# Reordered start-up of the graph phase (first tile's transposed split, weight splits, TensorE waits) and a last expert group finished and scattered in two halves

A Trainium2 kernel in raw Bass, reviewed for correctness before it was run.

## The reference

~~~python
import numpy as np
import jax
import jax.numpy as jnp
def _softmax(x, axis=-1):
    return jax.nn.softmax(x, axis=axis)
def _gelu(x):
    return jax.nn.gelu(x, approximate=True)
def _silu(x):
    return jax.nn.silu(x)
def _sigmoid(x):
    return jax.nn.sigmoid(x)
def _layernorm(x, axis=-1, eps=1e-05):
    m = jnp.mean(x, axis=axis, keepdims=True)
    v = jnp.var(x, axis=axis, keepdims=True)
    return (x - m) / jnp.sqrt(v + eps)
def _scatter_add(tgt, idx, src, axis=0):
    return tgt.at[idx].add(src)
def _segment_sum(src, seg, n):
    return jax.ops.segment_sum(src, seg, n)
kernel_name = 'mk_gps_d1_gnn_r8_09d5c0'
def setup_inputs(seed: int=0):
    np.random.seed(seed)
    _w = jnp.asarray
    def _rec_inputs():
        import jax
        import jax.numpy as jnp
        _gk = jax.random.key(seed)
        x = -0.0003713 + 1 * jax.random.normal(jax.random.fold_in(_gk, 1), (12500, 256), jnp.float32)
        src = jax.random.randint(jax.random.fold_in(_gk, 2), (200000,), 0, 12500, jnp.int32)
        dst = jnp.minimum((12500 * jax.random.uniform(jax.random.fold_in(_gk, 3), (200000,)) ** 2.0).astype(jnp.int32), 99999)
        _o = jnp.argsort(dst, stable=True)
        src = src[_o]
        dst = dst[_o]
        return (x, src, dst)
    x, src, dst = _rec_inputs()
    def _L0_gnn_setup():
        import jax, jax.numpy as jnp
        import numpy as np
        N, IN_CH, HEADS, OUT_CH, E = (6250, 256, 4, 64, 100000)
        key = jax.random.key(seed)
        k1, k2, k3, k4, k5 = jax.random.split(key, 5)
        x = jax.random.normal(k1, (N, IN_CH), dtype=jnp.float32)
        edge_index = jax.random.randint(k2, (2, E), 0, N, dtype=jnp.int64)
        bw = float(np.sqrt(6.0 / (IN_CH + HEADS * OUT_CH)))
        ba = float(np.sqrt(6.0 / (HEADS + OUT_CH)))
        weight = jax.random.uniform(k3, (IN_CH, HEADS * OUT_CH), jnp.float32, -bw, bw)
        attn_l = jax.random.uniform(k4, (HEADS, OUT_CH), jnp.float32, -ba, ba)
        attn_r = jax.random.uniform(k5, (HEADS, OUT_CH), jnp.float32, -ba, ba)
        return {'x': x, 'edge_index': edge_index, 'weight': weight, 'attn_l': attn_l, 'attn_r': attn_r}
    _L0_gnn_all = _L0_gnn_setup()
    _L0_gnn_in = {k: v for k, v in _L0_gnn_all.items() if k in ('weight', 'attn_l', 'attn_r')}
    del _L0_gnn_all
    def _L0_mix_setup():
        import jax, jax.numpy as jnp
        import numpy as np
        NUM_HEADS = 8
        key = jax.random.key(seed)
        ks = jax.random.split(key, 5)
        B, N, C = (8, 2048, 256)
        x = jax.random.normal(ks[0], (B, N, C), dtype=jnp.float32)
        Wq = jax.random.normal(ks[1], (C, C), dtype=jnp.float32) * 0.02
        Wkv = jax.random.normal(ks[2], (2 * C, C), dtype=jnp.float32) * 0.02
        Wproj = jax.random.normal(ks[3], (C, C), dtype=jnp.float32) * 0.02
        bproj = jnp.zeros((C,), dtype=jnp.float32)
        return {'x': x, 'Wq': Wq, 'Wkv': Wkv, 'Wproj': Wproj, 'bproj': bproj}
    _L0_mix_all = _L0_mix_setup()
    _L0_mix_in = {k: v for k, v in _L0_mix_all.items() if k in ('Wq', 'Wkv', 'Wproj', 'bproj')}
    del _L0_mix_all
    def _L0_ffn_setup():
        import math
        import jax, jax.numpy as jnp
        import numpy as np
        CAPACITY_FACTOR = 1.25
        key = jax.random.key(seed)
        ks = jax.random.split(key, 5)
        B, L, D, F, E = (8, 1024, 256, 1024, 8)
        h = jax.random.normal(ks[0], (B, L, D), dtype=jnp.float32)
        gate_w = jax.random.normal(ks[1], (D, E), dtype=jnp.float32) * 0.02
        gate_b = jnp.zeros((E,), dtype=jnp.float32)
        w1 = jax.random.normal(ks[2], (E, D, F), dtype=jnp.float32) * (1.0 / math.sqrt(D))
        b1 = jnp.zeros((E, F), dtype=jnp.float32)
        w2 = jax.random.normal(ks[3], (E, F, D), dtype=jnp.float32) * (1.0 / math.sqrt(F))
        b2 = jnp.zeros((E, D), dtype=jnp.float32)
        return {'h': h, 'gate_w': gate_w, 'gate_b': gate_b, 'w1': w1, 'b1': b1, 'w2': w2, 'b2': b2}
    _L0_ffn_all = _L0_ffn_setup()
    _L0_ffn_in = {k: v for k, v in _L0_ffn_all.items() if k in ('gate_w', 'gate_b', 'w1', 'b1', 'w2', 'b2')}
    del _L0_ffn_all
    return {'x': x, 'src': src, 'dst': dst, 'L0_gnn_weight': _L0_gnn_in['weight'], 'L0_gnn_attn_l': _L0_gnn_in['attn_l'], 'L0_gnn_attn_r': _L0_gnn_in['attn_r'], 'L0_mix_Wq': _L0_mix_in['Wq'], 'L0_mix_Wkv': _L0_mix_in['Wkv'], 'L0_mix_Wproj': _L0_mix_in['Wproj'], 'L0_mix_bproj': _L0_mix_in['bproj'], 'L0_ffn_gate_w': _L0_ffn_in['gate_w'], 'L0_ffn_gate_b': _L0_ffn_in['gate_b'], 'L0_ffn_w1': _L0_ffn_in['w1'], 'L0_ffn_b1': _L0_ffn_in['b1'], 'L0_ffn_w2': _L0_ffn_in['w2'], 'L0_ffn_b2': _L0_ffn_in['b2']}
def reference(x, src, dst, L0_gnn_weight, L0_gnn_attn_l, L0_gnn_attn_r, L0_mix_Wq, L0_mix_Wkv, L0_mix_Wproj, L0_mix_bproj, L0_ffn_gate_w, L0_ffn_gate_b, L0_ffn_w1, L0_ffn_b1, L0_ffn_w2, L0_ffn_b2):
    import jax
    import jax.numpy as jnp
    def _L0_gnn_ref(x, edge_index, weight, attn_l, attn_r):
        import jax, jax.numpy as jnp
        import numpy as np
        N, IN_CH, HEADS, OUT_CH, E = (6250, 256, 4, 64, 100000)
        heads, out_ch = attn_l.shape
        n = x.shape[0]
        xt = jnp.matmul(x, weight).reshape(-1, heads, out_ch)
        row, col = (edge_index[0], edge_index[1])
        alpha_l = jnp.einsum('ehd,hd->eh', xt[row], attn_l)
        alpha_r = jnp.einsum('ehd,hd->eh', xt[col], attn_r)
        alpha = jax.nn.softmax(jax.nn.leaky_relu(alpha_l + alpha_r, 0.01), axis=1)
        tmp = jnp.einsum('nh,nhd->nd', alpha[:n], xt[col[:n]])
        out = jnp.broadcast_to(tmp[:, None, :], (n, heads, out_ch))
        return out.reshape(n, heads * out_ch)
    def _L0_mix_ref(x, Wq, Wkv, Wproj, bproj):
        import jax, jax.numpy as jnp
        import numpy as np
        NUM_HEADS = 8
        B, N, C = x.shape
        h = NUM_HEADS
        d = C // h
        q = jnp.einsum('bnc,oc->bno', x, Wq).reshape(B, N, h, d).transpose(0, 2, 1, 3)
        kv = jnp.einsum('bnc,oc->bno', x, Wkv).reshape(B, N, 2, h, d)
        k = kv[:, :, 0].transpose(0, 2, 1, 3)
        v = kv[:, :, 1].transpose(0, 2, 1, 3)
        q = jax.nn.elu(q) + 1.0
        k = jax.nn.elu(k) + 1.0
        k_sum = k.sum(axis=2)
        D_inv = 1.0 / jnp.maximum(jnp.einsum('bhnd,bhd->bhn', q, k_sum), 1e-06)
        context = jnp.einsum('bhnd,bhne->bhde', k, v)
        attn = jnp.einsum('bhnd,bhde->bhne', q, context) * D_inv[..., None]
        out = attn.transpose(0, 2, 1, 3).reshape(B, N, C)
        out = jnp.einsum('bnc,oc->bno', out, Wproj) + bproj
        return out
    def _L0_ffn_ref(h, gate_w, gate_b, w1, b1, w2, b2):
        import math
        import jax, jax.numpy as jnp
        import numpy as np
        CAPACITY_FACTOR = 1.25
        B, L, D = h.shape
        E = gate_w.shape[1]
        T = B * L
        C = max(1, math.ceil(CAPACITY_FACTOR * T / E))
        x = h.reshape(T, D)
        logits = x @ gate_w + gate_b
        probs = jax.nn.softmax(logits, axis=-1)
        idx = jnp.argmax(probs, axis=-1)
        prb = jnp.take_along_axis(probs, idx[:, None], axis=1)[:, 0]
        one_hot = jax.nn.one_hot(idx, E, dtype=jnp.float32)
        pos = (jnp.cumsum(one_hot, axis=0) * one_hot).sum(-1).astype(jnp.int32) - 1
        kept = pos < C
        pos_safe = jnp.where(kept, pos, C)
        buf = jnp.zeros((E, C, D), dtype=h.dtype).at[idx, pos_safe].set(x, mode='drop')
        hmid = jax.nn.relu(jnp.einsum('ecd,edf->ecf', buf, w1) + b1[:, None, :])
        ybuf = jnp.einsum('ecf,efd->ecd', hmid, w2) + b2[:, None, :]
        pos_g = jnp.minimum(pos, C - 1)
        y_tok = ybuf[idx, pos_g] * (prb * kept)[:, None]
        y = y_tok.reshape(B, L, D)
        y = jnp.nan_to_num(y, nan=0.0, posinf=10000.0, neginf=-10000.0)
        return y
    edge_index = jnp.stack([src, dst])
    xn = _layernorm(x, axis=-1)
    x = x + _L0_gnn_ref(xn, edge_index, L0_gnn_weight, L0_gnn_attn_l, L0_gnn_attn_r) + _L0_mix_ref(xn[None], L0_mix_Wq, L0_mix_Wkv, L0_mix_Wproj, L0_mix_bproj)[0]
    x = x + _L0_ffn_ref(_layernorm(x, axis=-1)[None], L0_ffn_gate_w, L0_ffn_gate_b, L0_ffn_w1, L0_ffn_b1, L0_ffn_w2, L0_ffn_b2)[0]
    return x
_drawn_inputs = setup_inputs
def setup_inputs(seed=0):
    import zlib
    import numpy as np
    out = dict(_drawn_inputs(seed))
    spreads = {'L0_mix_bproj': (0.0, 0.1),
     'L0_ffn_gate_b': (0.0, 0.1),
     'L0_ffn_b1': (0.0, 0.734),
     'L0_ffn_b2': (0.0, 0.52)}
    factors = {'L0_mix_Wq': 8.0, 'L0_mix_Wkv': 8.0, 'L0_mix_Wproj': 8.0}
    for name, (base, spread) in spreads.items():
        noise = np.random.default_rng([zlib.crc32(name.encode()), seed]).standard_normal(out[name].shape)
        drawn = base * np.exp(spread * noise) if base else spread * noise
        out[name] = jnp.asarray(drawn.astype(out[name].dtype))
    for name, factor in factors.items():
        out[name] = (out[name] * factor).astype(out[name].dtype)
    return out
~~~

## The kernel before

This version passed the check below.

Parts that the change does not touch are left out, as marked.

~~~python
import math
from contextlib import ExitStack
import concourse.bass as bass
from concourse import mybir
ALU = mybir.AluOpType
ACT = mybir.ActivationFunctionType
F32 = mybir.dt.float32
F32R = mybir.dt.float32r
BF16 = mybir.dt.bfloat16
I32 = mybir.dt.int32
AX = mybir.AxisListType
P = 128
EPS = 1e-5
BIG = 1000000.0
ROUND = 12582912.0
def passed(eng, sem):
    eng.sem_inc(sem)
def split_dma(eng, out, in_, parts, sem):
    even = parts // 16 * 16
    eng.dma_start(out[0:even], in_[0:even]).then_inc(sem, 16)
    eng.dma_start(out[even:parts], in_[even:parts]).then_inc(sem, 16)
def over_tiles(eng, step, n):
# ... lines 23 to 28 left out
def gps_layer(nc, x, src, dst, gnn_w, attn_l, attn_r, wq, wkv, wproj, bproj,
              gate_w, gate_b, w1, b1, w2, b2, out):
    N, D = x.shape
    H, DH = attn_l.shape
    E, _, F = w1.shape
    QH = 8
    QD = D // QH
    KC = D // P
    T, J = 125, 4
    TS = T * J
    NS = N // TS
    assert NS * TS == N and NS % 2 == 1
    CAP = -(-5 * N // (4 * E))
    T3 = 124
    TS3 = T3 * J
    ST = -(-CAP // TS3)
    ROWS = ST * TS3
    NF = F // P
    HW = DH + E
    TW = H * HW + H
    XW = TW + H + E
    MW = D + E
    GW = D + 2
    table = nc.dram_tensor("graph_table", [N, TW], F32, kind="Internal").ap()
    table_l = nc.dram_tensor("alpha_l_table", [N, H], F32, kind="Internal").ap()
    NB = E * ROWS // T3
    base = ExitStack()
    def sb_in(stack, name, shape, dt=F32):
        return stack.enter_context(nc.sbuf_tensor(name, shape, dt))
    def ps_in(stack, name, shape):
        return stack.enter_context(nc.psum_tensor(name, shape, F32))
    def sem_in(stack, name):
        return stack.enter_context(nc.semaphore(name))
# ... lines 62 to 68 left out
    with base:
# ... lines 70 to 103 left out
        with ExitStack() as ph, nc.Block() as block:
# ... lines 105 to 228 left out
            @block.gpsimd
            def _(pool):
                nc.gpsimd.memset(ident[:, :], 0.0).then_inc(s_ident0, 1)
                pool.wait_ge(s_ident0, 1)
                nc.gpsimd.affine_select(out=ident[:, :], in_=ident[:, :], compare_op=ALU.not_equal, fill=1.0,
                                        base=0, pattern=[[-1, P]], channel_multiplier=1).then_inc(s_ident1, 1)
                nc.gpsimd.memset(whole, 1.0)
                nc.gpsimd.memset(g_pair, 0.0).then_inc(s_prep_set, 1)
                def rstd_of(s):
                    pool.wait_ge(s_aggr, J * (s + 1))
                    pool.wait_ge(s_xn_ready, s)
                    passed(pool, s_pool_passed)
                    nc.gpsimd.tensor_scalar(rstd[:, :], mv[:, :, 1], EPS, None, ALU.add).then_inc(s_var_ready, 1)
                    pool.wait_ge(s_var_ready, s + 1)
                    nc.gpsimd.tensor_tensor(rstd[:, :], rstd[:, :], mhalf[0:T, :], ALU.pow).then_inc(s_rstd_ready, 1)
                nc.gpsimd.memset(mhalf[:, :], -0.5).then_inc(s_mhalf_set, 1)
                pool.wait_ge(s_mhalf_set, 1)
                rstd_of(0)
                nc.gpsimd.memset(spread_at[:, :, :, :], 0.0)
# ... lines 248 to 255 left out
                rstd_of(1)
                pool.wait_ge(s_later_set, 1)
                nc.gpsimd.affine_select(out=ident_x[:, :], in_=ident_x[:, :], compare_op=ALU.not_equal, fill=1.0,
                                        base=0, pattern=[[-1, T]], channel_multiplier=1).then_inc(s_later_set, 1)
# ... lines 260 to 266 left out
                nc.gpsimd.iota(desc[:, :, :], [[0, J], [-1, E]], base=E, channel_multiplier=0,
                               allow_small_or_imprecise_dtypes=True)
                pool.wait_ge(s_later_set, 2)
                nc.gpsimd.affine_select(out=ident_x[:, :], in_=ident_x[:, :], compare_op=ALU.is_gt, fill=1.0,
                                        base=T, pattern=[[0, T]], channel_multiplier=-1)
# ... lines 272 to 280 left out
                nc.gpsimd.iota(base_b[:, :], [[0, J], [P * T3, E]], base=0, channel_multiplier=0,
                               allow_small_or_imprecise_dtypes=True)
                for j in range(J):
                    for c in range(KC):
                        at = spread_at[:, j, c, :].rearrange("p (h d) -> p h d", d=QD)
                        nc.gpsimd.affine_select(out=at, in_=at, compare_op=ALU.not_equal, fill=1.0,
                                                base=-(j * QH + c * (QH // KC)),
                                                pattern=[[-1, QH // KC], [0, QD]], channel_multiplier=1)
                with pool.Fori(3, NS) as s:
                    rstd_of(s)
            @block.scalar
            def _(act):
                def xn_high(s, par):
                    act.wait_ge(s_xn_ready, s + 1)
                    act.activation(xn_hi[:, par, :, 0:D], xn[:, :, :], ACT.Copy).then_inc(s_xnhi_ready, 1)
                act.wait_ge(s_const1, 1)
                xn_high(0, 0)
                for n, o in enumerate((wq_hi, wk_hi, wv_t, wp_t)):
                    act.wait_ge(s_w_t, n + 1)
                    act.activation(o[:, :, 0:D], psR[n][:, :].rearrange("p (c o) -> p c o", c=KC), ACT.Copy)\
                       .then_inc(s_wsplit, 1)
                act.wait_ge(s_prep_mm, 1)
                act.activation(wg_t, psG[1][:, :].rearrange("p (c o) -> p c o", c=KC), ACT.Copy).then_inc(s_wgt, 1)
                act.wait_ge(s_wa, 4)
                act.wait_ge(s_prep, 6)
                act.activation(wx_hi[:, :, :], wx_f[:, :, :], ACT.Copy).then_inc(s_wsplit, 1)
                def step(s, par, h, last):
                    act.wait_ge(s_t_done, s + 1)
                    for c in range(KC):
                        act.activation(xt_hi[:, c, :], psT[c][:, 0:TS], ACT.Copy).then_inc(s_hit_done, 1)
                    for c in range(KC):
                        act.wait_ge(s_q_mm, KC * s + c + 1)
                        act.wait_ge(s_q_done, KC * s)
                        act.activation(eq[:, c, :], psR[c][:, 0:TS], ACT.Exp).then_inc(s_eq_exp, 1)
                    for n in range(2):
                        act.wait_ge(s_k_mm, 2 * s + n + 1)
                        act.wait_ge(s_k_done, 2 * s)
                        act.activation(ek[:, n, :, :], psR[2 + n][0:T, :].rearrange("p (j o) -> p j o", j=2),
                                       ACT.Exp).then_inc(s_ek_exp, 1)
                    for n in range(2):
                        act.wait_ge(s_k_done, 2 * s + n + 1)
                        act.wait_ge(s_g_done, s)
                        act.activation(k_hi[:, 2 * n:2 * n + 2, :], kf[:, n, :, :], ACT.Copy).then_inc(s_khi_done, 1)
                    if not last:
                        act.wait_ge(s_g_done, s)
                        xn_high(s + 1, 1 - par)
                    for j in range(J):
                        act.wait_ge(s_xt_mm, J * s + j + 1)
                        if j == 0:
                            act.wait_ge(tab_out[par], 48 * h)
                            if not (isinstance(s, int) and s < 2):
                                act.wait_ge(s_xl_done, s - 1)
                        act.activation(tab_sb[:, par, j, :], psR[j][0:T, 0:XW], ACT.Copy).then_inc(s_tab_ready, 1)
                over_tiles(act, step, NS)
            @block.vector
            def _(dve):
# ... lines 337 to 350 left out
                def norm(s, par):
                    dve.wait_ge(s_rstd_ready, s + 1)
                    dve.wait_ge(s_t_done, s)
                    dve.wait_ge(s_xnhi_ready, s)
                    nc.vector.scalar_tensor_tensor(std1[:, par, :], mv[:, :, 1], EPS, rstd[:, :], ALU.add, ALU.mult)\
# ... lines 356 to 360 left out
                def xn_low(s, par):
                    dve.wait_ge(s_xnhi_ready, s + 1)
                    nc.vector.tensor_tensor(xn_lo[:, par, :, 0:D], xn[:, :, :],
                                            xn_hi[:, par, :, 0:D].bitcast(F32), ALU.subtract).then_inc(s_xnlo_ready, 1)
                def x_logits(s, par):
                    dve.wait_ge(s_std1, s + 1)
                    dve.wait_ge(s_tab_ready, J * (s + 1))
                    nc.vector.tensor_tensor(xl_all[:, bass.ds(s, 1), :, :].rearrange("p a j e -> p (a j) e"),
                                            tab_sb[:, par, :, TW + H:XW], wide(std1[:, par, :], E), ALU.mult)\
                      .then_inc(s_xl_done, 1)
                dve.wait_ge(s_ident1, 1)
                nc.vector.tensor_reduce(by_d, ident[:, :].rearrange("p (a d) -> p d a", d=DH), axis=AX.X, op=ALU.add)\
                  .then_inc(s_prep, 1)
                dve.wait_ge(s_prep, 1)
                nc.vector.tensor_copy(same_d.rearrange("p (a d) -> p a d", d=DH),
                                      by_d.rearrange("p (a d) -> p a d", a=1).broadcast_to([P, P // DH, DH]))\
                  .then_inc(s_prep, 1)
                stats(0, 0, 0)
                norm(0, 0)
                xn_low(0, 0)
                dve.wait_ge(s_w_in, 16 * 8)
                dve.wait_ge(s_prep_mm, 1)
                nc.vector.scalar_tensor_tensor(gwc[:, :, :], psG[0][:, 0:E].rearrange("p (a e) -> p a e", a=1)
                                               .broadcast_to([P, KC, E]), -1.0 / D, gate_in, ALU.mult, ALU.add)\
                  .then_inc(s_prep, 1)
                for c in range(KC):
                    ins = nc.vector.tensor_copy(wx_f[:, c, 0:H * HW].rearrange("p (h w) -> p h w", h=H)[:, :, 0:DH],
                                                wg_raw[:, c, :].rearrange("p (h d) -> p h d", h=H))
                dve.wait_ge(s_prep, 3)
                nc.vector.tensor_copy(wx_f[:, :, TW + H:XW], gwc[:, :, :])
                dve.wait_ge(s_prep_mm, 2)
                nc.vector.tensor_copy(wp_t[:, :, D:MW], psG[0][:, 2 * E:4 * E].rearrange("p (c e) -> p c e", c=KC))
                dve.wait_ge(s_prep_set, 1)
                for n in range(P // DH):
                    ins = nc.vector.tensor_copy(g_pair[n * DH:(n + 1) * DH, n * E:(n + 1) * E],
                                                psG[0][n * DH:(n + 1) * DH, E:2 * E])
                ins.then_inc(s_prep, 1)
                for n in range(2):
                    dve.wait_ge(s_wa, 2 * n)
                    nc.vector.tensor_tensor(wprod[:, :, :], wg_raw,
                                            attn_bc[:, n:n + 1, :].broadcast_to([P, KC, D]), ALU.mult).then_inc(s_wa, 1)
                    dve.wait_ge(s_wa, 2 * n + 1)
                    nc.vector.tensor_reduce(wx_f[:, :, H * HW + n * H:H * HW + (n + 1) * H],
                                            wprod[:, :, :].rearrange("p c (h d) -> p c h d", h=H),
                                            axis=AX.X, op=ALU.add).then_inc(s_wa, 1)
                dve.wait_ge(s_prep_mm, 3)
                for c in range(KC):
                    nc.vector.tensor_copy(wx_f[:, c, 0:H * HW].rearrange("p (h w) -> p h w", h=H)[:, :, DH:HW],
                                          psG[0][:, 32 + c * H * E:32 + (c + 1) * H * E].rearrange("p (h e) -> p h e", h=H))\
                      .then_inc(s_prep, 1)
                for n, (hi, lo) in enumerate(((wq_hi, wq_lo), (wk_hi, wk_lo))):
                    dve.wait_ge(s_wsplit, n + 1)
                    nc.vector.tensor_tensor(lo[:, :, :], psR[n][:, :].rearrange("p (c o) -> p c o", c=KC),
                                            hi[:, :, :].bitcast(F32), ALU.subtract).then_inc(s_wsplit_lo, 1)
                dve.wait_ge(s_wsplit, 5)
                nc.vector.tensor_tensor(wx_lo[:, :, :], wx_f[:, :, :], wx_hi[:, :, :].bitcast(F32),
                                        ALU.subtract).then_inc(s_wsplit_lo, 1)
                def step(s, par, h, last):
                    for c in range(KC):
                        dve.wait_ge(s_hit_done, KC * s + c + 1)
                        nc.vector.tensor_tensor(xt_lo[:, c, :], psT[c][:, 0:TS], xt_hi[:, c, :].bitcast(F32),
                                                ALU.subtract).then_inc(s_lot_done, 1)
                    if not (isinstance(s, int) and s == 0):
                        x_logits(s - 1, 1 - par)
                    if not last:
                        stats(s + 1, 1 - par, h + par)
                    for c in range(KC):
                        dve.wait_ge(s_eq_exp, KC * s + c + 1)
                        nc.vector.tensor_scalar(eq[:, c, :], eq[:, c, :], 1.0, None, ALU.min).then_inc(s_eq_min, 1)
                        dve.wait_ge(s_eq_min, KC * s + c + 1)
                        nc.vector.scalar_tensor_tensor(q_all[:, c, bass.ds(s * TS, TS)], psR[c][:, 0:TS], 1.0,
                                                       eq[:, c, :], ALU.add, ALU.max).then_inc(s_q_done, 1)
                    for n in range(2):
                        dve.wait_ge(s_ek_exp, 2 * s + n + 1)
                        nc.vector.tensor_scalar(ek[:, n, :, :], ek[:, n, :, :], 1.0, None, ALU.min).then_inc(s_ek_min, 1)
                        dve.wait_ge(s_ek_min, 2 * s + n + 1)
                        dve.wait_ge(s_khi_done, 2 * s)
                        dve.wait_ge(s_klo_done, 2 * s)
                        nc.vector.scalar_tensor_tensor(kf[:, n, :, :],
                                                       psR[2 + n][0:T, :].rearrange("p (j o) -> p j o", j=2), 1.0,
                                                       ek[:, n, :, :], ALU.add, ALU.max).then_inc(s_k_done, 1)
                    if not last:
                        norm(s + 1, 1 - par)
                    for n in range(2):
                        dve.wait_ge(s_khi_done, 2 * s + n + 1)
                        nc.vector.tensor_tensor(k_lo[:, 2 * n:2 * n + 2, :], kf[:, n, :, :],
                                                k_hi[:, 2 * n:2 * n + 2, :].bitcast(F32),
                                                ALU.subtract).then_inc(s_klo_done, 1)
                    if not last:
                        dve.wait_ge(s_g_done, s)
# ... lines 451 to 457 left out
            def _(pe):
                pe.wait_ge(s_ident1, 1)
                def transposes(s):
                    pe.wait_ge(s_xn_ready, s + 1)
                    pe.wait_ge(s_hit_done, KC * s)
                    pe.wait_ge(s_lot_done, KC * s)
                    for c in range(KC):
                        for j in range(J):
                            ins = nc.tensor.transpose(psT[c][:, j * T:(j + 1) * T], xn[:, j, c * P:(c + 1) * P],
                                                      ident[0:T, 0:T])
                    ins.then_inc(s_t_done, 1)
                transposes(0)
                pe.wait_ge(s_w_in, 16 * 8)
# ... lines 471 to 485 left out
                for c in range(KC):
                    nc.tensor.matmul(psG[0][:, E:2 * E], same_d, gwc[:, c, :], start=c == 0, stop=c == KC - 1)
                for ic in range(KC):
                    for oc in range(KC):
                        ins = nc.tensor.matmul(psG[0][:, (2 + ic) * E:(3 + ic) * E], wqkvp[:, 3, oc, ic * P:ic * P + P],
                                               gwc[:, oc, :], start=oc == 0, stop=oc == KC - 1)
                ins.then_inc(s_prep_mm, 1)
                pe.wait_ge(s_prep, 4)
                pe.wait_ge(s_wgt, 1)
                for ic in range(KC):
                    for oc in range(KC):
                        at = 32 + ic * H * E + oc * 2 * E
                        ins = nc.tensor.matmul(psG[0][:, at:at + 2 * E], wg_t[:, oc, ic * P:ic * P + P], g_pair,
                                               start=True, stop=True)
                ins.then_inc(s_prep_mm, 1)
                pe.wait_ge(s_wsplit, 5)
                pe.wait_ge(s_wsplit_lo, 3)
                def step(s, par, h, last):
                    first = isinstance(s, int) and s == 0
                    pe.wait_ge(s_hit_done, KC * (s + 1))
                    pe.wait_ge(s_lot_done, KC * (s + 1))
                    pe.wait_ge(s_tab_ready, J * s)
                    for c in range(KC):
                        n = 0
                        for wgt, xt in ((wq_hi, xt_hi), (wq_lo, xt_hi), (wq_hi, xt_lo)):
                            for kc in range(KC):
                                ins = nc.tensor.matmul(psR[c][:, 0:TS], wgt[:, kc, c * P:(c + 1) * P], xt[:, kc, :],
                                                       start=n == 0, stop=n == 3 * KC - 1)
                                n += 1
                        ins.then_inc(s_q_mm, 1)
                    for j in range(J):
                        n = 0
                        for xt, wgt in ((xt_hi, wk_hi), (xt_hi, wk_lo), (xt_lo, wk_hi)):
                            for kc in range(KC):
                                ins = nc.tensor.matmul(psR[2 + j // 2][0:T, (j % 2) * D:(j % 2 + 1) * D],
                                                       xt[:, kc, j * T:(j + 1) * T], wgt[:, kc, :],
                                                       start=n == 0, stop=n == 3 * KC - 1)
                                n += 1
                        if j % 2:
                            ins.then_inc(s_k_mm, 1)
                    for j in range(J):
                        if j < KC:
                            pe.wait_ge(s_q_done, KC * s + j + 1)
                        else:
                            pe.wait_ge(s_k_done, 2 * s + j - KC + 1)
                        n = 0
                        for xt, wgt in ((xt_hi, wx_hi), (xt_hi, wx_lo), (xt_lo, wx_hi)):
                            for kc in range(KC):
                                ins = nc.tensor.matmul(psR[j][0:T, 0:XW], xt[:, kc, j * T:(j + 1) * T], wgt[:, kc, :],
                                                       start=n == 0, stop=n == 3 * KC - 1)
                                n += 1
                        ins.then_inc(s_xt_mm, 1)
                    if not last:
                        transposes(s + 1)
                    pe.wait_ge(s_khi_done, 2 * (s + 1))
                    pe.wait_ge(s_klo_done, 2 * (s + 1))
# ... lines 542 to 551 left out
        with ExitStack() as ph, nc.Block() as block:
            def sb2(name, shape, dt=F32):
                return sb_in(ph, name, shape, dt)
            HJ = J * QH
# ... lines 556 to 656 left out
            NATT, NPR, NLG, NROUTE, NPLACE, NAWAY = 7, 3, 3, 11, 4, 9
# ... lines 658 to 704 left out
            @block.gpsimd
            def _(pool):
                def gather(s, par, n):
                    pool.wait_ge(idx_in[par], 16 * n)
                    passed(pool, s_pool_passed)
                    for n, (to, of) in enumerate(((gl, table_l), (gx, table))):
# ... lines 711 to 715 left out
                gather(1, 1, 1)
                pool.wait_ge(s_bg_done, 2)
                for s in range(2):
                    nc.gpsimd.tensor_copy(x_sb[0:T, s, :, D:MW], xl_all[:, s, :, :]).then_inc(s_xl, 1)
                def step(s, par, h, ahead):
                    if ahead > 1:
                        pool.wait_ge(s_pr, NPR * s + 1)
                        gather(s + 2, par, h + 2)
                over_steps(pool, step)
                pool.wait_ge(s_qp_done, KC * (NS - 3))
                nc.gpsimd.memset(q_all[0:T3, 0, KC * F + NF * D + E * D + P:KC * F + NF * D + E * D + P + ST * J * D], 0.0)
            @block.scalar
            def _(act):
                act.preload_act_table_set("natural_log_exp_and_others")
                for c in range(KC):
                    act.wait_ge(s_gt_mm, KC)
                    act.activation(gt_sb[:, c, :], psB[c][:, 0:D], ACT.Copy).then_inc(s_gt_sb_done, 1)
                def inverse_t(s):
                    act.wait_ge(s_inv_mm, s + 1)
                    act.wait_ge(s_b_mm, KC * s)
                    act.activation(inv_t[:, :], inv_at, ACT.Copy).then_inc(s_inv_t, 1)
                def q_copy(s):
                    act.wait_ge(s_d_mm, s)
                    act.activation(q_cur[:, :, :], q_all[:, :, bass.ds(s * TS, TS)], ACT.Copy).then_inc(s_q_cur, 1)
                def hots(s, j):
                    act.activation(at_row[:, j, :], away[:, j, 0:T3], ACT.Relu, bias=1.0, scale=-1.0)\
# ... lines 742 to 1105 left out
        with ExitStack() as ph, nc.Block() as block:
# ... lines 1107 to 1119 left out
            NG = E * ST
# ... lines 1121 to 1193 left out
            LAG = 3
# ... lines 1195 to 1207 left out
            def _(sp):
# ... lines 1209 to 1219 left out
                over_experts(sp, body)
                sp.wait_ge(sc[0], 16 * J * (NG // 2))
                sp.wait_ge(sc[1], 16 * J * (NG // 2))
            @block.gpsimd
            def _(pool):
                def gather(g, slot):
                    if isinstance(g, int) and g < ST:
                        at = row_at[:, J * g:J * (g + 1)]
                    else:
                        at = from_i[:, slot, :]
                        pool.wait_ge(s_o_ready, g - ST + 1)
                        nc.gpsimd.tensor_copy(at, row_at[:, bass.ds(J * g, J)]).then_inc(s_from, 1)
                        pool.wait_ge(s_from, g - ST + 1)
                        passed(pool, s_pool_passed)
                    for j in range(J):
                        pool.indirect_dma_start(out=xr[:, slot, j, :], out_offset=None, in_=out,
                                                in_offset=bass.IndirectOffsetOnAxis(ap=at[:, j:j + 1], axis=0),
                                                bounds_check=N - 1, oob_is_err=False).then_inc(xr_in[slot], 16)
                def scatter(n, par, used):
                    pool.wait_ge(sc[par], 16 * J * used)
                    nc.gpsimd.tensor_copy(to_i[:, par, :], row_at[:, bass.ds(J * (n - 1), J)]).then_inc(s_to, 1)
                    pool.wait_ge(s_to, n)
                    pool.wait_ge(s_o_ready, n)
                    passed(pool, s_pool_passed)
                    for j in range(J):
                        pool.indirect_dma_start(out=out, in_=o_sb[:, par, j, :], in_offset=None,
                                                out_offset=bass.IndirectOffsetOnAxis(ap=to_i[:, par, j:j + 1], axis=0),
                                                bounds_check=N - 1, oob_is_err=False).then_inc(sc[par], 16)
                for g in range(ST):
                    gather(g, g)
                def body(e, last):
                    for st in range(ST):
                        if not is_first(e, st):
                            scatter(ST * e + st, 1 - st % 2, e * (ST // 2) + (st - 1) // 2)
                            if not (last and st > 0):
                                gather(ST * e + st + ST - 1, (st - 1) % ST)
                over_experts(pool, body)
                scatter(NG, 1, NG // 2 - 1)
            @block.scalar
            def _(act):
                def split_w1(f, n):
                    loaded(act, n)
                    act.activation(w1_hi[:, :, f * P:(f + 1) * P], w1_raw[:, :, f * P:(f + 1) * P], ACT.Copy)\
                       .then_inc(s_w1hi, 1)
                def split_w2(f, n):
                    loaded(act, n)
                    act.activation(w2_hi[:, f, :], w2_raw[:, f, :], ACT.Copy).then_inc(s_w2hi, 1)
                def root(g):
                    act.wait_ge(s_aggr, J * (g + 1))
                    act.wait_ge(s_rstd_ready, g)
                    act.activation(std[:, :], mv[:, :, 1], ACT.Sqrt, bias=eps_c[0:T3, :]).then_inc(s_std_ready, 1)
                def normal(g, slot):
                    act.wait_ge(s_nmr_ready, g + 1)
                    act.wait_ge(s_t_done, g)
                    for j in range(J):
                        ins = act.activation(xn3[:, j, :], xr[:, slot, j, :], ACT.Identity, bias=nmr[:, j:j + 1],
                                             scale=rstd[:, j:j + 1])
                    ins.then_inc(s_xn_ready, 1)
                def high_t(g, par):
                    act.wait_ge(s_t_done, g + 1)
                    for c in range(KC):
                        act.activation(xt_hi[:, par, c, :], psX[c][:, 0:TS3], ACT.Copy).then_inc(s_hit, 1)
                act.wait_ge(s_eps_set, 1)
                for f in range(NF):
                    split_w1(f, 1)
                act.wait_ge(s_b1_t, 1)
                act.activation(b1_sb[:, :], psY[0][0][:, 0:E * NF], ACT.Copy).then_inc(s_b1_set, 1)
                root(0)
                normal(0, 0)
                high_t(0, 0)
                act.wait_ge(s_b1_set, 1)
                def times_prob(n, pair):
                    if pair == 0:
                        act.wait_ge(s_yp_done, n - 1)
                        act.wait_ge(s_limits_done, 2 * (n - 1))
                        act.wait_ge(s_fin_done, n - 1)
                    act.wait_ge(s_yb_done, 2 * (n - 1) + pair + 1)
                    for j in range(2 * pair, 2 * pair + 2):
                        ins = act.activation(ys[:, j, :], yb[:, j, :], ACT.Copy, scale=prob[:, bass.ds(J * (n - 1) + j, 1)])
                    ins.then_inc(s_ys_done, 1)
                def body(e, last):
                    for st in range(ST):
                        g, par = ST * e + st, st % 2
                        end = last and st == ST - 1
                        for f in range(NF):
# ... lines 1305 to 1309 left out
                            act.activation(h_hi[:, f % 4, :], psH[f % 2][:, 0:TS3], ACT.Relu,
                                           bias=b1_sb[:, bass.ds(e * NF + f, 1)]).then_inc(s_hhi_ready, 1)
                            act.activation(hf[:, f % 4, :], psH[f % 2][:, 0:TS3], ACT.Relu,
                                           bias=b1_sb[:, bass.ds(e * NF + f, 1)]).then_inc(s_hf_ready, 1)
                            if is_first(e, st):
                                split_w2(f, 1)
# ... lines 1316 to 1335 left out
            def _(dve):
                nc.vector.memset(eps_c[:, :], EPS).then_inc(s_eps_set, 1)
                def split_w1(f, n):
                    dve.wait_ge(s_w1hi, NF * (n - 1) + f + 1)
                    nc.vector.tensor_tensor(w1_lo[:, :, f * P:(f + 1) * P], w1_raw[:, :, f * P:(f + 1) * P],
                                            w1_hi[:, :, f * P:(f + 1) * P].bitcast(F32), ALU.subtract).then_inc(s_w1lo, 1)
                def split_w2(f, n):
                    dve.wait_ge(s_w2hi, NF * (n - 1) + f + 1)
                    nc.vector.tensor_tensor(w2_lo[:, f, :], w2_raw[:, f, :], w2_hi[:, f, :].bitcast(F32),
                                            ALU.subtract).then_inc(s_w2lo, 1)
                def stats(g, slot, n):
                    dve.wait_ge(xr_in[slot], 16 * J * n)
                    for j in range(J):
                        nc.vector.bn_stats(st6[:, j, :], xr[:, slot, j, :]).then_inc(s_stats, 1)
                    dve.wait_ge(s_xn_ready, g)
                    dve.wait_ge(s_stats, J * (g + 1))
# ... lines 1352 to 1360 left out
                def low_t(g, par):
                    for c in range(KC):
                        dve.wait_ge(s_hit, KC * g + c + 1)
                        nc.vector.tensor_tensor(xt_lo[:, par, c, :], psX[c][:, 0:TS3], xt_hi[:, par, c, :].bitcast(F32),
                                                ALU.subtract).then_inc(s_lot, 1)
                for f in range(NF):
                    split_w1(f, 1)
# ... lines 1368 to 1371 left out
                dve.wait_ge(s_b1_set, 1)
                def limits(n):
                    dve.wait_ge(s_ys_done, 2 * n)
                    nc.vector.tensor_scalar(top[:, :, :], ys[:, :, :], 1e4, 1e4, ALU.is_ge, ALU.mult)\
                      .then_inc(s_limits_done, 1)
                    nc.vector.tensor_scalar(bottom[:, :, :], ys[:, :, :], -1e4, 1e4, ALU.is_le, ALU.mult)\
                      .then_inc(s_limits_done, 1)
                def finite(n):
                    nc.vector.tensor_scalar(fin[:, :, :], ys[:, :, :], 0.0, 0.0, ALU.mult, ALU.is_equal)\
                      .then_inc(s_fin_done, 1)
                    dve.wait_ge(s_limits_done, 2 * n)
                    dve.wait_ge(s_o_ready, n - 1)
                    nc.vector.tensor_tensor(yc[:, :, :], top[:, :, :], bottom[:, :, :], ALU.subtract).then_inc(s_yz_done, 1)
                def keep_finite(n):
                    dve.wait_ge(s_yz_done, n)
                    dve.wait_ge(s_fin_done, n)
                    passed(dve, s_dve_passed)
                    nc.vector.copy_predicated(yc[:, :, :], fin[:, :, :], ys[:, :, :]).then_inc(s_yp_done, 1)
                def sums(n, par, slot, used):
                    dve.wait_ge(sc[par], 16 * J * used)
                    dve.wait_ge(s_yp_done, n)
                    nc.vector.tensor_tensor(o_sb[:, par, :, :], yc[:, :, :], xr[:, slot, :, :], ALU.add)\
                      .then_inc(s_o_ready, 1)
                def with_bias(n, par, e):
                    dve.wait_ge(s_ys_done, 2 * (n - 1))
                    dve.wait_ge(s_w2_mm, NF * n)
                    for pair in range(2):
                        nc.vector.tensor_tensor(yb[:, 2 * pair:2 * pair + 2, :],
                                                psY[par][pair][0:T3, :].rearrange("p (j d) -> p j d", j=2),
                                                b2_bc[:, bass.ds(e, 1), :].broadcast_to([T3, 2, D]),
                                                ALU.add).then_inc(s_yb_done, 1)
                def body(e, last):
                    for st in range(ST):
# ... lines 1405 to 1407 left out
                        for f in range(NF):
# ... lines 1409 to 1414 left out
                            nc.vector.tensor_tensor(h_lo[:, f % 4, :], hf[:, f % 4, :], h_hi[:, f % 4, :].bitcast(F32),
                                                    ALU.subtract).then_inc(s_hlo_ready, 1)
                            if is_first(e, st):
                                split_w2(f, 1)
# ... lines 1419 to 1425 left out
                                finite(g)
                            if f == 6 and not end:
                                low_t(g + 1, 1 - par)
                            if f == 6 and after:
                                keep_finite(g)
                            if f == 7 and after:
                                sums(g, 1 - par, (st - 1) % ST, e * (ST // 2) + (st - 1) // 2)
                            if st == ST - 1 and not last:
                                split_w1(f, e + 2)
                                if f >= LAG:
                                    split_w2(f - LAG, e + 2)
                            if st == 0 and f < LAG and not is_first(e, 0):
                                split_w2(NF - LAG + f, e + 1)
                over_experts(dve, body)
                with_bias(NG, 1, E - 1)
                limits(NG)
                finite(NG)
                keep_finite(NG)
                sums(NG, 1, ST - 1, NG // 2 - 1)
            @block.tensor
            def _(pe):
                def transposes(g):
                    pe.wait_ge(s_xn_ready, g + 1)
                    pe.wait_ge(s_hit, KC * g)
                    pe.wait_ge(s_lot, KC * g)
                    for c in range(KC):
                        for j in range(J):
                            ins = nc.tensor.transpose(psX[c][:, j * T3:(j + 1) * T3], xn3[:, j, c * P:(c + 1) * P],
                                                      ident[0:T3, 0:T3])
                    ins.then_inc(s_t_done, 1)
                pe.wait_ge(s_first_in, 80)
                nc.tensor.transpose(psY[0][0][:, 0:E * NF], b1_rows[:, :], ident[0:E * NF, 0:E * NF]).then_inc(s_b1_t, 1)
                transposes(0)
                pe.wait_ge(s_b1_set, 1)
# ... lines 1460 to 1505 left out
_INS = ["x", "src", "dst", "L0_gnn_weight", "L0_gnn_attn_l", "L0_gnn_attn_r", "L0_mix_Wq", "L0_mix_Wkv",
        "L0_mix_Wproj", "L0_mix_bproj", "L0_ffn_gate_w", "L0_ffn_gate_b", "L0_ffn_w1", "L0_ffn_b1",
        "L0_ffn_w2", "L0_ffn_b2"]
def kernel(**inputs):
# ... lines 1510 to 1515 left out
    for name in _INS:
        a = _np.ascontiguousarray(inputs[name])
        arrays[f"in_{name}"] = a
        args.append(nc.dram_tensor(f"in_{name}", a.shape, _mybir.dt.from_np(a.dtype), kind="ExternalInput").ap())
    out = nc.dram_tensor("out_0", arrays["in_x"].shape, _mybir.dt.float32, kind="ExternalOutput").ap()
# ... lines 1521 to 1524 left out
~~~

## The change

The start of the first phase is meant to overlap better. The high and low split of the first transposed tile and the low parts of the query and key weights are computed while the remaining weight preparation is still under way, and TensorE starts each group of matmuls as soon as the operands of that group exist. At the end of the expert phase the last group is finished in two pairs of row blocks, so the scatter of the first pair runs while VectorE works on the second. No arithmetic changes.

~~~diff
--- before.py
+++ after.py
@@ -292,10 +292,15 @@
             def _(act):
                 def xn_high(s, par):
                     act.wait_ge(s_xn_ready, s + 1)
                     act.activation(xn_hi[:, par, :, 0:D], xn[:, :, :], ACT.Copy).then_inc(s_xnhi_ready, 1)
+                def xt_high(s):
+                    act.wait_ge(s_t_done, s + 1)
+                    for c in range(KC):
+                        act.activation(xt_hi[:, c, :], psT[c][:, 0:TS], ACT.Copy).then_inc(s_hit_done, 1)
                 act.wait_ge(s_const1, 1)
                 xn_high(0, 0)
+                xt_high(0)
                 for n, o in enumerate((wq_hi, wk_hi, wv_t, wp_t)):
                     act.wait_ge(s_w_t, n + 1)
                     act.activation(o[:, :, 0:D], psR[n][:, :].rearrange("p (c o) -> p c o", c=KC), ACT.Copy)\
                        .then_inc(s_wsplit, 1)
@@ -304,11 +309,10 @@
                 act.wait_ge(s_wa, 4)
                 act.wait_ge(s_prep, 6)
                 act.activation(wx_hi[:, :, :], wx_f[:, :, :], ACT.Copy).then_inc(s_wsplit, 1)
                 def step(s, par, h, last):
-                    act.wait_ge(s_t_done, s + 1)
-                    for c in range(KC):
-                        act.activation(xt_hi[:, c, :], psT[c][:, 0:TS], ACT.Copy).then_inc(s_hit_done, 1)
+                    if not (isinstance(s, int) and s == 0):
+                        xt_high(s)
                     for c in range(KC):
                         act.wait_ge(s_q_mm, KC * s + c + 1)
                         act.wait_ge(s_q_done, KC * s)
                         act.activation(eq[:, c, :], psR[c][:, 0:TS], ACT.Exp).then_inc(s_eq_exp, 1)
@@ -374,11 +378,21 @@
                 dve.wait_ge(s_prep, 1)
                 nc.vector.tensor_copy(same_d.rearrange("p (a d) -> p a d", d=DH),
                                       by_d.rearrange("p (a d) -> p a d", a=1).broadcast_to([P, P // DH, DH]))\
                   .then_inc(s_prep, 1)
+                def xt_low(s):
+                    for c in range(KC):
+                        dve.wait_ge(s_hit_done, KC * s + c + 1)
+                        nc.vector.tensor_tensor(xt_lo[:, c, :], psT[c][:, 0:TS], xt_hi[:, c, :].bitcast(F32),
+                                                ALU.subtract).then_inc(s_lot_done, 1)
                 stats(0, 0, 0)
                 norm(0, 0)
                 xn_low(0, 0)
+                xt_low(0)
+                for n, (hi, lo) in enumerate(((wq_hi, wq_lo), (wk_hi, wk_lo))):
+                    dve.wait_ge(s_wsplit, n + 1)
+                    nc.vector.tensor_tensor(lo[:, :, :], psR[n][:, :].rearrange("p (c o) -> p c o", c=KC),
+                                            hi[:, :, :].bitcast(F32), ALU.subtract).then_inc(s_wsplit_lo, 1)
                 dve.wait_ge(s_w_in, 16 * 8)
                 dve.wait_ge(s_prep_mm, 1)
                 nc.vector.scalar_tensor_tensor(gwc[:, :, :], psG[0][:, 0:E].rearrange("p (a e) -> p a e", a=1)
                                                .broadcast_to([P, KC, E]), -1.0 / D, gate_in, ALU.mult, ALU.add)\
@@ -407,21 +421,14 @@
                 for c in range(KC):
                     nc.vector.tensor_copy(wx_f[:, c, 0:H * HW].rearrange("p (h w) -> p h w", h=H)[:, :, DH:HW],
                                           psG[0][:, 32 + c * H * E:32 + (c + 1) * H * E].rearrange("p (h e) -> p h e", h=H))\
                       .then_inc(s_prep, 1)
-                for n, (hi, lo) in enumerate(((wq_hi, wq_lo), (wk_hi, wk_lo))):
-                    dve.wait_ge(s_wsplit, n + 1)
-                    nc.vector.tensor_tensor(lo[:, :, :], psR[n][:, :].rearrange("p (c o) -> p c o", c=KC),
-                                            hi[:, :, :].bitcast(F32), ALU.subtract).then_inc(s_wsplit_lo, 1)
                 dve.wait_ge(s_wsplit, 5)
                 nc.vector.tensor_tensor(wx_lo[:, :, :], wx_f[:, :, :], wx_hi[:, :, :].bitcast(F32),
                                         ALU.subtract).then_inc(s_wsplit_lo, 1)
                 def step(s, par, h, last):
-                    for c in range(KC):
-                        dve.wait_ge(s_hit_done, KC * s + c + 1)
-                        nc.vector.tensor_tensor(xt_lo[:, c, :], psT[c][:, 0:TS], xt_hi[:, c, :].bitcast(F32),
-                                                ALU.subtract).then_inc(s_lot_done, 1)
                     if not (isinstance(s, int) and s == 0):
+                        xt_low(s)
                         x_logits(s - 1, 1 - par)
                     if not last:
                         stats(s + 1, 1 - par, h + par)
                     for c in range(KC):
@@ -497,23 +504,26 @@
                         at = 32 + ic * H * E + oc * 2 * E
                         ins = nc.tensor.matmul(psG[0][:, at:at + 2 * E], wg_t[:, oc, ic * P:ic * P + P], g_pair,
                                                start=True, stop=True)
                 ins.then_inc(s_prep_mm, 1)
-                pe.wait_ge(s_wsplit, 5)
-                pe.wait_ge(s_wsplit_lo, 3)
                 def step(s, par, h, last):
                     first = isinstance(s, int) and s == 0
                     pe.wait_ge(s_hit_done, KC * (s + 1))
                     pe.wait_ge(s_lot_done, KC * (s + 1))
                     pe.wait_ge(s_tab_ready, J * s)
+                    if first:
+                        pe.wait_ge(s_wsplit, 2)
+                        pe.wait_ge(s_wsplit_lo, 2)
                     for c in range(KC):
                         n = 0
                         for wgt, xt in ((wq_hi, xt_hi), (wq_lo, xt_hi), (wq_hi, xt_lo)):
                             for kc in range(KC):
                                 ins = nc.tensor.matmul(psR[c][:, 0:TS], wgt[:, kc, c * P:(c + 1) * P], xt[:, kc, :],
                                                        start=n == 0, stop=n == 3 * KC - 1)
                                 n += 1
                         ins.then_inc(s_q_mm, 1)
+                    if first:
+                        pe.wait_ge(s_wsplit, 4)
                     for j in range(J):
                         n = 0
                         for xt, wgt in ((xt_hi, wk_hi), (xt_hi, wk_lo), (xt_lo, wk_hi)):
                             for kc in range(KC):
@@ -522,8 +532,11 @@
                                                        start=n == 0, stop=n == 3 * KC - 1)
                                 n += 1
                         if j % 2:
                             ins.then_inc(s_k_mm, 1)
+                    if first:
+                        pe.wait_ge(s_wsplit, 5)
+                        pe.wait_ge(s_wsplit_lo, 3)
                     for j in range(J):
                         if j < KC:
                             pe.wait_ge(s_q_done, KC * s + j + 1)
                         else:
@@ -1253,9 +1266,18 @@
                             scatter(ST * e + st, 1 - st % 2, e * (ST // 2) + (st - 1) // 2)
                             if not (last and st > 0):
                                 gather(ST * e + st + ST - 1, (st - 1) % ST)
                 over_experts(pool, body)
-                scatter(NG, 1, NG // 2 - 1)
+                pool.wait_ge(sc[1], 16 * J * (NG // 2 - 1))
+                nc.gpsimd.tensor_copy(to_i[:, 1, :], row_at[:, J * (NG - 1):J * NG]).then_inc(s_to, 1)
+                pool.wait_ge(s_to, NG)
+                for pair in range(2):
+                    pool.wait_ge(s_o_ready, NG + pair)
+                    passed(pool, s_pool_passed)
+                    for j in range(2 * pair, 2 * pair + 2):
+                        pool.indirect_dma_start(out=out, in_=o_sb[:, 1, j, :], in_offset=None,
+                                                out_offset=bass.IndirectOffsetOnAxis(ap=to_i[:, 1, j:j + 1], axis=0),
+                                                bounds_check=N - 1, oob_is_err=False).then_inc(sc[1], 16)
             @block.scalar
             def _(act):
                 def split_w1(f, n):
                     loaded(act, n)
@@ -1437,12 +1459,29 @@
                             if st == 0 and f < LAG and not is_first(e, 0):
                                 split_w2(NF - LAG + f, e + 1)
                 over_experts(dve, body)
                 with_bias(NG, 1, E - 1)
-                limits(NG)
-                finite(NG)
-                keep_finite(NG)
-                sums(NG, 1, ST - 1, NG // 2 - 1)
+                dve.wait_ge(sc[1], 16 * J * (NG // 2 - 1))
+                for pair in range(2):
+                    half = slice(2 * pair, 2 * pair + 2)
+                    dve.wait_ge(s_ys_done, 2 * (NG - 1) + pair + 1)
+                    nc.vector.tensor_scalar(top[:, half, :], ys[:, half, :], 1e4, 1e4, ALU.is_ge, ALU.mult)\
+                      .then_inc(s_limits_done, 1)
+                    nc.vector.tensor_scalar(bottom[:, half, :], ys[:, half, :], -1e4, 1e4, ALU.is_le, ALU.mult)\
+                      .then_inc(s_limits_done, 1)
+                    nc.vector.tensor_scalar(fin[:, half, :], ys[:, half, :], 0.0, 0.0, ALU.mult, ALU.is_equal)\
+                      .then_inc(s_fin_done, 1)
+                    dve.wait_ge(s_limits_done, 2 * (NG + pair))
+                    dve.wait_ge(s_o_ready, NG - 1)
+                    nc.vector.tensor_tensor(yc[:, half, :], top[:, half, :], bottom[:, half, :], ALU.subtract)\
+                      .then_inc(s_yz_done, 1)
+                    dve.wait_ge(s_yz_done, NG + pair)
+                    dve.wait_ge(s_fin_done, NG + pair)
+                    passed(dve, s_dve_passed)
+                    nc.vector.copy_predicated(yc[:, half, :], fin[:, half, :], ys[:, half, :]).then_inc(s_yp_done, 1)
+                    dve.wait_ge(s_yp_done, NG + pair)
+                    nc.vector.tensor_tensor(o_sb[:, 1, half, :], yc[:, half, :], xr[:, ST - 1, half, :], ALU.add)\
+                      .then_inc(s_o_ready, 1)
             @block.tensor
             def _(pe):
                 def transposes(g):
                     pe.wait_ge(s_xn_ready, g + 1)
~~~

## The check

The check is the build for the chip, then a run in the instruction-level simulator with its race detector on. The run must end, and the outputs must be finite and agree with the reference within bounds. The ways it can end:

A. it passes
B. a data race: two accesses to the same memory (SBUF, PSUM or DRAM) that nothing orders, a PSUM bank conflict among them
C. a semaphore race: a wait that different increments can meet, or an increment or clear that is not ordered with a wait and can change what the wait sees
D. deadlock or hang: instructions wait on each other for ever, whether the build finds the cycle, the simulator stops, or the run times out
E. NaN or inf turns up in an output or on the way
F. wrong values: finite, but they differ from the reference by more than the check allows
G. a read of memory that was never written or still holds another tile's data, or an access out of bounds
H. the build refuses the kernel: no space, an operand or instruction that the hardware rules do not allow, or a check of the builder such as low-precision accumulation
I. the chip stops the program with an error

## The review, before the run

**PSUM banks psR at start-up (highest risk).** The single barrier `s_wsplit, 5` / `s_wsplit_lo, 3` is now three waits.
- The q matmuls overwrite psR[0] and psR[1], which held transposed wq and wk. Their readers are ScalarE (`s_wsplit` 1, 2) and VectorE's low split (`s_wsplit_lo` 1, 2). `pe.wait_ge(s_wsplit, 2)` and `pe.wait_ge(s_wsplit_lo, 2)` cover both readers and the operands wq_hi and wq_lo.
- The k matmuls overwrite psR[2] and psR[3], read only by the ScalarE copies to wv_t and wp_t. `pe.wait_ge(s_wsplit, 4)` covers them; wk_hi and wk_lo are already covered.
- The wx matmuls need wx_hi (5) and wx_lo (3), and both waits stand before them.
- One engine increments each semaphore, in program order, so each threshold names one event.

The Trainium skill's PSUM page says two engines on one bank and quadrant collide even for reads. VectorE reads psR[n] only after ScalarE's increment n+1, when ScalarE has moved to another bank.

**psG.** VectorE's last read of psG[0] precedes wx_lo in its stream, and ScalarE's read of psG[1] precedes wx_hi. The accumulating matmuls gated by `s_khi_done` and `s_klo_done` still come after both waits.

**xt_hi, xt_lo, psT.** `xt_high(0)` waits `s_t_done` 1, and `xt_low(0)` waits `s_hit_done` 1 and 2. Step 0 skips both, so each semaphore still gains KC=2 per tile. `transposes(1)` still needs 2 of each. For s>0, `s_t_done` s+1 follows all matmuls of step s-1 that read xt_hi, so overwriting xt_hi is ordered.

**Deadlock at start-up.** ScalarE now blocks on `transposes(0)`, which needs only the identity and xn. VectorE needs `s_wsplit` 2 before gwc, hence `s_w_t` 2. This closes a cycle only if TensorE waits for gwc (`s_prep` 3) before the wq/wk transposes. Those lines are not shown, but gwc's first use is the `same_d` matmul directly after them, so the wait almost certainly stands last.

**Hidden aliases (least trust).** `whole`, `same_d`, `g_pair`, `wg_t` and `wg_raw` look like views of larger storage.
- A view inside xt_hi or xt_lo would now be overwritten early.
- ScalarE's first write of `eq` may now overlap VectorE's wx_lo, so wx_f inside `eq` would race.
- wx_f is indexed like a tensor of its own, and the views fit best in q_all, whose first write still follows wx_lo on VectorE. No shown line suggests the bad case.

**Tail counts.** ST=4, NG=32, J=4. After the loop `s_limits_done`=62, and `s_fin_done`, `s_yz_done`, `s_yp_done` and `s_o_ready` are each 31.
- Pair 0 waits `s_ys_done` 63, limits 64, yz/fin/yp 32, and raises `s_o_ready` to 32.
- Pair 1 waits 64, 66 and 33, and raises it to 33. GpSimd waits 32, then 33.
- `s_to` reaches 32 as awaited.
- `sc[1]`: 15 earlier scatters give 960, the wait on both engines. Four more DMAs give 1024, which SP awaits. The increments past 960 follow `s_o_ready` 32, hence follow VectorE's wait.

**Reuse in the tail.** `s_ys_done` 63 comes from `times_prob(NG, 0)`, which waited for yp 31, limits 62 and fin 31, so top, bottom and fin are free. `s_o_ready` 31 frees yc, and `sc[1]` 960 frees o_sb[:, 1] and to_i[:, 1]. While pair 0's DMAs read j=0,1, VectorE writes j=2,3, which are disjoint bytes. ScalarE's second half of ys is likewise disjoint from what VectorE reads.

**Same-engine dependences.** The skill's VectorE page says consecutive dependent instructions need a semaphore. Every producer and consumer in the new tail has one, including `s_yp_done` before the final add.

**Shapes and numerics.** row_at has 128 columns, so `124:128` fits. xr slot ST-1 matches the old call. The operations and operands are unchanged.

Chances: A 0.88, B 0.05, C 0.01, D 0.03, E 0.005, F 0.01, G 0.005, H 0.01, I 0.00.
Forecast: A.

## The result

The version passed the check.

## An earlier try

An earlier version of this change failed with a data race:

~~~text
RaceCondition: Single-core race (core 0)
WRITE(to_i) without proper synchronization with prior op READ(to_i) that updates s_sc1 to 912, but this WRITE only waited on s_sc1 >= 896.
Prior Instruction I-4659 :  PL DMACopy out=[dt.float32@out_0_set:[[256, 12500], [1, 256]]] in=[dt.float32@q_all_set+19520:[[25000, 124], [1, 256]], dt.int32@to_i_set+4:[[8, 124], [1, 1]], R[Pool_val_12499_4657]] queue=qPoolDynamic mode=Copy oob_is_err=False cce_op=AluOpType.bypass single_packet=False ant_dge_precooked=False  update:S[s_sc1]+=16
Current Instruction I-4686 :  PL TensorCopy out=[dt.int32@to_i_set+4:[[8, 124], [1, 4]]] in=[dt.int32@row_at_set+124:[[128, 124], [1, 4]]]  update:S[s_to]++1
~~~

From that version to this one:

~~~diff
--- before.py
+++ after.py
@@ -1261,18 +1261,19 @@
                 for g in range(ST):
                     gather(g, g)
                 def body(e, last):
                     for st in range(ST):
                         if not is_first(e, st):
                             scatter(ST * e + st, 1 - st % 2, e * (ST // 2) + (st - 1) // 2)
                             if not (last and st > 0):
                                 gather(ST * e + st + ST - 1, (st - 1) % ST)
                 over_experts(pool, body)
+                pool.wait_ge(sc[1], 16 * J * (NG // 2 - 1))
                 nc.gpsimd.tensor_copy(to_i[:, 1, :], row_at[:, J * (NG - 1):J * NG]).then_inc(s_to, 1)
                 pool.wait_ge(s_to, NG)
                 for pair in range(2):
                     pool.wait_ge(s_o_ready, NG + pair)
                     passed(pool, s_pool_passed)
                     for j in range(2 * pair, 2 * pair + 2):
                         pool.indirect_dma_start(out=out, in_=o_sb[:, 1, j, :], in_offset=None,
                                                 out_offset=bass.IndirectOffsetOnAxis(ap=to_i[:, 1, j:j + 1], axis=0),
                                                 bounds_check=N - 1, oob_is_err=False).then_inc(sc[1], 16)
~~~

## Which parts matter

Each of these was run through the same check:

- the change without its part at lines 296 to 310 (from `act.wait_ge(s_const1, 1)`) of the kernel before: deadlocked ("DeadlockException: Deadlock detected! / simulate(): machine quiescent with 33 timeline(s) still parked — deadlock: /   core 0 I-217: parked on SemWait { wait: SyncWait { sync_type: semaphore, id: 125, ant_name: Some("s_aggr"), wait_mode: sem_ge_imm, wait_value: Some(8), wait_reg: None }, receive_overhead_ns: 8 }")
- the change without its part at lines 1257 to 1444 (from `scatter(NG, 1, NG // 2 - 1)`) of the kernel before: passed the check

## Why

The version passed, so every doubt that depends on left-out lines (hidden views, the order of TensorE's weight preparation) is closed only as far as this simulator and its race detector can see.

**to_i in the tail.** This is the place with direct evidence. Unless it waits first, GpSimd writes `to_i[:, 1, :]` while earlier scatters that use those indices may still be in flight. With ST=4, NG=32 and J=4, the last loop scatter on parity 1 is e=7, st=2. It passes used=14, waits for 896, and its four DMAs raise `sc[1]` to 912, 928, 944 and 960.

The earlier try lacked `pool.wait_ge(sc[1], 16 * J * (NG // 2 - 1))`. It failed with "updates s_sc1 to 912, but this WRITE only waited on s_sc1 >= 896". The 912 is the first of those four DMAs.

VectorE's own wait for 960 did not help. It reaches GpSimd only through `s_o_ready` 32, and that wait stands after the write of `to_i`. The old `scatter(NG, 1, NG // 2 - 1)` held the wait inside its body, and unrolling the call dropped it. The fix restores the count 16·4·15 = 960.

**sc[1] as a shared count.** Every wait shown is for the full total of a scatter. When 960 is awaited, no DMA beyond the fifteenth scatter has been issued: pair 0's DMAs need `s_o_ready` 32, which VectorE raises after its own wait for 960. The final four bring 1024, which SP awaits.

**Halves.** Each semaphore that VectorE raises in the tail gains one increment per pair (`s_limits_done` two). The waits `NG + pair` and `2 * (NG + pair)` match 32/33 and 64/66. If `s_o_ready` were raised once for both pairs, GpSimd's wait for 33 would hang (not run). Pair 0's DMAs read j=0,1 of `o_sb` while VectorE writes j=2,3.

**Start-up cycle.** In VectorE's new order, `xt_low(0)` with its wait for `s_hit_done` stands before every increment of `s_wa`. In ScalarE's old order, `act.wait_ge(s_wa, 4)` stands before the first increment of `s_hit_done`, in step 0. With ScalarE's part left out, VectorE therefore waits for ScalarE and ScalarE for VectorE. That run deadlocked.

The one printed timeline waits for `s_aggr` 8, which is J·(1+1) and matches GpSimd's `rstd_of(1)`. It waits for statistics that VectorE makes only in step 0, so it is a consequence. The cycle itself is read from the code. The early `xt_high(0)` breaks it: it needs only `s_t_done` 1, from `transposes(0)`, which stands ahead of TensorE's wait for the weights.

**psR.** Step 0's matmuls overwrite banks that held transposed weights. `pe.wait_ge(s_wsplit, 2)`, `pe.wait_ge(s_wsplit_lo, 2)` and `pe.wait_ge(s_wsplit, 4)` name the readers.

Before step 0, TensorE has also passed `pe.wait_ge(s_prep, 4)` and `pe.wait_ge(s_wgt, 1)`. ScalarE raises `s_wgt` after its four psR copies, and VectorE raises `s_prep` to 4 after both low splits. The first two gates thus largely restate an order already present. The third, `s_wsplit` 5 with `s_wsplit_lo` 3, names `wx_hi` and `wx_lo`. It too has a second order beside it: the wait for `s_q_done` 1 just behind it is met by VectorE, which raises that semaphore after `wx_lo` in its stream, and `wx_lo` waited for `s_wsplit` 5. Whether the detector would accept the kernel without any of these gates was not run.

**Counts.** Step 0 skips `xt_high` and `xt_low`, so `s_hit_done` and `s_lot_done` gain two per tile. Without the skip they would run one tile ahead and `pe.wait_ge(s_hit_done, KC * (s + 1))` would pass too early (not run).

The run without the tail's change also passed, so the start-up part holds on its own.

## On a chip

Nothing shown measures whether the new overlap saves time on a chip. The PSUM skill page says two engines on one bank and quadrant at the same time raise an error. In the moved start-up splits the shown code keeps VectorE at least one psR or psT tensor behind ScalarE, with 500 or 512 fp32 columns used in each, but the bank placement itself lies in lines left out.

## The review in hindsight

The forecast was right. In the tail, the step that decided it was counting `sc[1]` to 960, "the wait on both engines", and concluding that this frees `o_sb[:, 1]` and `to_i[:, 1]`. The earlier try lacked GpSimd's half of exactly that and raced on `to_i`.

At start-up, the step was that ScalarE "now blocks on `transposes(0)`, which needs only the identity and xn".

Two things are thinner. The review never says why ScalarE's early `xt_high(0)` is required: `act.wait_ge(s_wa, 4)` stands before the old place of the `s_hit_done` increment, while VectorE now waits for `s_hit_done` before it raises `s_wa`. The run without that part deadlocked.

It also ranks the three psR gates as the highest risk without noticing that `pe.wait_ge(s_wgt, 1)` and `pe.wait_ge(s_prep, 4)`, both printed, already stand ahead of the first two.

Its doubt about hidden views was fair, and the pass closes it as far as the simulator's race detector reaches.

## What to carry to other kernels

When a helper call is unrolled to split its work, list every wait in its body and put each before the access it guarded, on the same engine. A wait on another engine helps only from the point where its signal is received; in the earlier try that was after the index buffer had been overwritten. When a consumer is moved earlier on one engine, check that the producer on the other engine stands ahead of any wait that the consumer's engine satisfies only after that consumer, or the two block each other.
